# A change to a kernel

A Trainium2 kernel in Tile for eight cores. Each change is traced through the code before it is run; then its result is given, and at the end why.

## The inputs

From the reference program:

~~~python
kernel_name = 'mk_sandwich_d1_jaxref_r4_e4b3e1'
~~~

The reference program's inputs, by name, type and shape, before any split over the cores:

~~~text
L0_attn_x: bfloat16 [8, 512, 256]
L0_attn_W_qkv: bfloat16 [768, 256]
L0_attn_W_o: bfloat16 [256, 256]
L0_attn_W_LTM: bfloat16 [16, 16, 16]
L0_attn_V_gs: bfloat16 [16]
L0_attn_V_T0: bfloat16 [16]
L0_attn_beta_tau: bfloat16 [16]
L0_attn_beta_gm: bfloat16 [16]
L0_attn_C_ch: bfloat16 [16]
L0_attn_gamma: bfloat16 [16]
L0_attn_alpha_ppd: bfloat16 [1]
L0_attn_IC_threshold: bfloat16 [1]
L0_ffn_W_fc: bfloat16 [1024, 256]
L0_ffn_W_proj: bfloat16 [256, 1024]
~~~

## The kernel

This version passes the check below.

~~~python
import ml_dtypes
import numpy as np
from concourse import mybir
F32, F16, BF16 = mybir.dt.float32, mybir.dt.float16, mybir.dt.bfloat16
ALU = mybir.AluOpType
ACT = mybir.ActivationFunctionType
EPS = 1e-5
SCALE = 256.0
def input_shard_spec():
    eight = ("core_a", "core_b", "hbm")
    return {"L0_attn_x": (eight, None, None), "L0_ffn_W_fc": (eight, None), "L0_ffn_W_proj": (None, eight)}
def _spike_thresholds(beta=0.9, threshold=1.0, steps=5):
    f = np.float32
    def count(y):
        mem, n = f(0), 0
        for _ in range(steps):
            reset = f(1.0) if mem - f(threshold) > 0 else f(0.0)
            mem = f(f(f(beta) * mem) + y) - f(reset * f(threshold))
            n += int(mem - f(threshold) > 0)
        return n
    res = []
    for k in range(1, steps + 1):
        lo, hi = f(0), f(4)
        while True:
            mid = f((np.float64(lo) + np.float64(hi)) / 2)
            if mid <= lo or mid >= hi:
                break
            if count(mid) >= k:
                hi = mid
            else:
                lo = mid
        res.append(float(lo))
    return res
def _constants():
    p = np.arange(128)
    eye = np.eye(128)
    blk = (p[:, None] // 16 == p[None, :] // 16).astype(np.float64)
    perm = np.zeros((128, 128))
    perm[p, (p % 16) * 8 + p // 16] = 1
    ind = (p[:, None] % 16 == np.arange(16)[None, :]).astype(np.float64)
    mh = (p[:, None] // 16 == np.arange(8)[None, :]).astype(np.float64)
    sel = np.zeros((128, 4, 128))
    for g in range(2):
        sel[g * 8 + p % 8, g, p] = 1
        sel[g * 8 + p // 16, 2 + g, p] = 1
    cb = np.concatenate([eye, eye - blk / 16, blk / 16, perm, ind, mh], 1)
    dl, h = np.meshgrid(np.arange(4), np.arange(8), indexing="ij")
    me = ((p[:, None, None] // 8 % 4 == dl) & (p[:, None, None] % 8 == h)).reshape(128, 32)
    ch = np.concatenate([eye, np.repeat(me, 16, axis=1), mh], 1)
    cen = (np.eye(256) - 1 / 256).reshape(2, 128, 256).transpose(1, 0, 2).reshape(128, 512)
    return (cb.astype(ml_dtypes.bfloat16), sel[:16].reshape(16, 512).astype(ml_dtypes.bfloat16),
            ch.astype(np.float16), cen.astype(np.float16))
def kernel(tc, ins, outs):
    nc = tc.nc
    x_in, out = ins["L0_attn_x"], outs[0]
    theta = _spike_thresholds()
    cb_np, sel_np, ch_np, cen_np = _constants()
    cb_d = nc.inline_tensor(cb_np, name="const_bf")
    sel_d = nc.inline_tensor(sel_np, name="const_sel")
    ch_d = nc.inline_tensor(ch_np, name="const_fp")
    cen_d = nc.inline_tensor(cen_np, name="const_cen")
    v, s, pe, gp = nc.vector, nc.scalar, nc.tensor, nc.gpsimd
    E = mybir.EngineType
    with (
        tc.sbuf_pool(name="res", bufs=1) as res,
        tc.sbuf_pool(name="wk", bufs=3) as wk,
        tc.sbuf_pool(name="w2", bufs=2) as w2,
        tc.sbuf_pool(name="w4", bufs=4) as w4,
    ):
      with (
        tc.psum_pool(name="pev", bufs=2) as pev,
        tc.psum_pool(name="ps", bufs=2) as ps,
        tc.psum_pool(name="py", bufs=1) as py,
      ):
        s.preload_act_table_set("natural_log_exp_and_others")
        def T(shape, dt, name):
            return res.tile(shape, dt, name=name)
        def bank(name="sm", dt=F32, shape=None):
            return (py if name[0] == "y" else ps).tile([128] + list(shape or [512]), dt, name=name)
        def ev():
            return pev.tile([128, 2, 512], F32, name="ev")
        zz = T([128, 512], BF16, "zz")
        v.memset(zz[:], 0.0)
        xb = T([128, 4, 256], BF16, "xb")
        xv = x_in[:, :, :].rearrange("o (c j) d -> c (o j) d", j=4)
        wqkv = T([128, 6, 256], BF16, "wqkv")
        wqv = ins["L0_attn_W_qkv"][:, :].rearrange("(b p) d -> p b d", p=128)
        cb = T([128, cb_np.shape[1]], BF16, "cb")
        selt = T([16, 512], BF16, "selt")
        ch = T([128, ch_np.shape[1]], F16, "ch")
        cen = T([128, 2, 256], F16, "cen")
        wn = T([128, 2, 16], BF16, "wn")
        pr = [T([16, 4], BF16, f"pr{i}") for i in range(2)]
        wo = T([128, 2, 256], BF16, "wo")
        wfl = T([128, 4, 128], BF16, "wfl")
        def param(eng, i):
            n = ["V_gs", "V_T0", "beta_tau", "C_ch", "beta_gm", "gamma", "alpha_ppd", "IC_threshold"][i]
            src = ins["L0_attn_" + n][:].rearrange("(h o) -> h o", o=1)
            eng.dma_start(out=pr[i // 4][:, i % 4 : i % 4 + 1], in_=src if i < 6 else src.broadcast_to([16, 1]))
        nc.sync.dma_start(out=xb[:, 0:2], in_=xv[:, 0:2])
        s.dma_start(out=xb[:, 2:4], in_=xv[:, 2:4])
        gp.dma_start(out=wn[:], in_=ins["L0_attn_W_LTM"][:, :, :].rearrange("(g h) d e -> (h d) g e", g=2))
        nc.sync.dma_start(out=wqkv[:, 2:6], in_=wqv[:, 2:6])
        param(gp, 2)
        param(s, 0)
        nc.sync.dma_start(out=cb[:], in_=cb_d[:, :])
        param(gp, 3)
        param(s, 1)
        nc.sync.dma_start(out=selt[:], in_=sel_d[:, :])
        nc.sync.dma_start(out=ch[:], in_=ch_d[:, :])
        param(gp, 4)
        param(gp, 5)
        nc.sync.dma_start(out=wqkv[:, 0:2], in_=wqv[:, 0:2])
        param(nc.sync, 6)
        param(nc.sync, 7)
        nc.sync.dma_start(out=wfl[:, 0:2], in_=ins["L0_ffn_W_fc"][:, :].rearrange("p (b d) -> p b d", b=2))
        nc.sync.dma_start(out=wfl[:, 2:4], in_=ins["L0_ffn_W_proj"][:, :].rearrange("(b p) d -> p b d", p=128))
        nc.sync.dma_start(out=wo[:], in_=ins["L0_attn_W_o"][:, :].rearrange("(b p) d -> p b d", p=128))
        nc.sync.dma_start(out=cen[:], in_=cen_d[:, :].rearrange("p (k d) -> p k d", k=2))
        identb, mcen, j16, permc, ind, mhb = (
            cb[:, 0:128], cb[:, 128:256], cb[:, 256:384], cb[:, 384:512], cb[:, 512:528], cb[:, 528:536])
        sel = selt[:].rearrange("p (q m) -> p q m", q=4)
        identh, mexp, mhh = ch[:, 0:128], ch[:, 128:640], ch[:, 640:648]
        XR = T([128, 4, 2, 4, 4, 4, 8], F16, "XR")
        S = T([128, 8, 514], F16, "S")
        rd = T([128, 4, 2, 16], F16, "rd")
        rp = T([128, 5, 2, 16], F32, "rp")
        rc4 = T([128, 2, 4, 4, 128], F32, "rc4")
        every = [T([128, 8, 256], BF16, f"every{j}") for j in range(4)]
        mine = [T([128, 256], BF16, f"mine{j}") for j in range(4)]
        wfp = T([128, 4, 128], F16, "wfp")
        wfT8 = T([128, 8, 512], F16, "wfT8")
        cc_ctx = tc.collective(replica_groups=[list(range(8))], shared_outs=[e[:] for e in every] + [wfT8[:]], sems=5)
        cc = cc_ctx.__enter__()
        order = tc.manual_schedule(engines={E.PE, E.DVE, E.Activation, E.Pool})
        order.__enter__()
        gp.memset(S[:, :, 0:1], 0.0)
        gp.memset(rd[:, 3], 1.0)
        gp.memset(rp[:, 0], 1.0)
        def rstd_of(var, name, n, eps=EPS, scale=1.0):
            t = w2.tile([128, n], F32, name="ln_" + name)
            s.activation(t[:], var, ACT.Ln, bias=eps, scale=scale)
            r = w2.tile([128, n], F32, name="rs_" + name)
            s.activation(r[:], t[:], ACT.Exp, scale=-0.5)
            return r
        def warm(n):
            w = bank("y1")
            for _ in range(n):
                pe.matmul(w[:], zz[:, 0:128], zz[:], start=True, stop=True)
        warm(9)
        st1 = T([128, 4, 6], F32, "st1")
        mv1 = T([128, 4, 2], F32, "mv1")
        rs1 = [None, None]
        for h in range(2):
            for j in (2 * h, 2 * h + 1):
                v.bn_stats(st1[:, j, :], xb[:, j, :])
            for j in (2 * h, 2 * h + 1):
                v.bn_aggr(mv1[:, j, :], st1[:, j, :])
            rs1[h] = rstd_of(mv1[:, 2 * h : 2 * h + 2, 1], "l1", 2)
        wqT = T([128, 2, 256], F16, "wqT")
        wkT = T([128, 2, 256], F16, "wkT")
        wvT = T([128, 2, 2, 16, 8], F16, "wvT")
        tk = bank(shape=[2, 256])
        for kt in range(2):
            for g in range(2):
                pe.matmul(tk[:, kt, g * 128 : (g + 1) * 128], wqkv[:, 2 + g, kt * 128 : (kt + 1) * 128], mcen, start=True, stop=True)
        s.copy(wkT[:], tk[:])
        bd = T([128, 2, 8, 16], BF16, "bd")
        for g in range(2):
            gp.tensor_tensor(
                bd[:, g], mhb.unsqueeze(2).broadcast_to([128, 8, 16]), wn[:, g].unsqueeze(1).broadcast_to([128, 8, 16]), op=ALU.mult)
        gp.memset(XR[:].rearrange("p j g q l m h -> p (j g q l m h)").bitcast(mybir.dt.uint32), 0)
        xn = T([128, 4, 256], F16, "xn")
        xnT = T([128, 2, 4, 128], F16, "xnT")
        tps = []
        for h in range(2):
            tps.append(py.tile([128, 2, 2, 128], F16, name=f"y{h}"))
            for j in (2 * h, 2 * h + 1):
                v.tensor_scalar(xn[:, j, :], xb[:, j, :], mv1[:, j, 0:1], rs1[h][:, j % 2 : j % 2 + 1], op0=ALU.subtract, op1=ALU.mult)
                for kt in range(2):
                    pe.transpose(tps[h][:, kt, j % 2, :], xn[:, j, kt * 128 : (kt + 1) * 128], identh)
            s.copy(xnT[:, :, 2 * h : 2 * h + 2, :], tps[h][:])
            if h == 0:
                tv = bank(dt=BF16, shape=[4, 128])
                for kt in range(2):
                    for g in range(2):
                        pe.transpose(tv[:, kt * 2 + g, :], wqkv[:, 4 + g, kt * 128 : (kt + 1) * 128], identb)
        s.copy(wvT[:].rearrange("p k g d h -> p (k g) d h"), tv[:].rearrange("p k (h d) -> p k d h", h=8))
        nm1 = T([128, 4], F32, "nm1")
        mh32 = T([128, 8], F32, "mh32")
        gp.tensor_copy(mh32[:], mhb)
        def per_head(dst, t):
            for i in range(4):
                pe.matmul(dst[:, i // 2, (i % 2) * 8 : (i % 2) * 8 + 4], sel[:, i, :], t[:], start=True, stop=True)
        pv_ps = bank(shape=[6, 16])
        pe.matmul(pv_ps[:, 0:2, :], permc, wn[:], start=True, stop=True)
        for g in range(2):
            pe.matmul(pv_ps[:, 2 + g, :], bd[:, g].rearrange("p h e -> p (h e)"), ind, start=True, stop=True)
        per_head(pv_ps[:, 4:6, :], pr[0])
        pvs = T([128, 6, 16], F32, "pvs")
        v.tensor_copy(pvs[:, 0:4], pv_ps[:, 0:4])
        v.tensor_copy(pvs[:, 4:6].rearrange("p a (b i) -> p a b i", i=8)[:, :, :, 0:4], pv_ps[:, 4:6].rearrange("p a (b i) -> p a b i", i=8)[:, :, :, 0:4])
        pv = pvs[:, 0:4, :]
        prm = pvs[:, 4:6, :].rearrange("p a (b i) -> p (a b) i", i=8)
        def project(lhs, t):
            for kt in range(2):
                pe.matmul(t, lhs(kt), xnT[:, kt].rearrange("p j c -> p (j c)"), start=kt == 0, stop=kt == 1)
        q16 = [T([128, 512], F16, f"q16_{g}") for g in range(2)]
        k16 = [T([128, 512], F16, f"k16_{g}") for g in range(2)]
        v16 = [T([128, 512], F16, f"v16_{g}") for g in range(2)]
        qz = [T([128, 4, 128], F16, f"qz_{g}") for g in range(2)]
        ksq = [T([128, 512], BF16, f"ksq_{g}") for g in range(2)]
        kps = [None, None]
        def k_proj(g):
            kps[g] = bank(f"y{g}")
            project(lambda kt: wkT[:, kt, g * 128 : (g + 1) * 128], kps[g][:])
            s.activation(ksq[g][:], kps[g][:], ACT.Square)
        def v_proj(g):
            vp = bank()
            project(lambda kt: wvT[:, kt, g].rearrange("p d h -> p (d h)"), vp[:])
            return vp
        def q_proj(g):
            qp = bank()
            project(lambda kt: wqT[:, kt, g * 128 : (g + 1) * 128], qp[:])
            s.copy(q16[g][:], qp[:])
        def q_zero(g):
            gp.tensor_copy(qz[g][:].rearrange("p j c -> p (j c)"), q16[g][:])
            gp.memset(qz[g][:, :, 0:1], 0.0)
        def k_rstd(g):
            kv = bank()
            pe.matmul(kv[:], j16, ksq[g][:], start=True, stop=True)
            kl = w2.tile([128, 512], F32, name="kl")
            s.activation(kl[:], kv[:], ACT.Ln, bias=EPS)
            s.activation(kl[:], kl[:], ACT.Exp, scale=-0.5)
            return kl
        def k_norm(g, kl):
            v.tensor_tensor(k16[g][:], kps[g][:], kl[:], op=ALU.mult)
        def b16(ap):
            return ap.broadcast_to([128, 4, 16])
        def b2(i):
            return prm[:, 2:4, i : i + 1].broadcast_to([128, 2, 16])
        def bb(i):
            return prb[:, :, i : i + 1].broadcast_to([128, 2, 16])
        k_proj(0)
        dv = T([128, 4, 1], F32, "dv")
        v.tensor_tensor(dv[:], prm[:, :, 0:1], prm[:, :, 1:2], op=ALU.subtract)
        V4 = T([128, 4, 16], F32, "V4")
        v.tensor_tensor(V4[:], pv, b16(dv[:]), op=ALU.add)
        ab = T([128, 4, 16], F32, "ab")
        v.scalar_tensor_tensor(ab[:], V4[:], -1.0, V4[:], op0=ALU.mult, op1=ALU.max)
        s.activation(ab[:], ab[:], ACT.Exp, scale=-1.0)
        s.activation(ab[:], ab[:], ACT.Ln, bias=1.0)
        nbt = T([128, 4, 1], F32, "nbt")
        v.reciprocal(nbt[:], prm[:, :, 3:4])
        v.scalar_tensor_tensor(nbt[:], prm[:, :, 2:3], -1.0, nbt[:], op0=ALU.mult, op1=ALU.mult)
        wB = T([128, 2, 16], F16, "wB")
        XW = T([128, 2, 16, 8], F16, "XW")
        gp.tensor_scalar(wB[:], pv[:, 2:4, :], SCALE, None, op0=ALU.mult)
        gp.tensor_tensor(
            XW[:].rearrange("p g d h -> p (g d) h"), wB[:].rearrange("p g d -> p (g d)").unsqueeze(2).broadcast_to([128, 32, 8]),
            mhh.unsqueeze(1).broadcast_to([128, 32, 8]), op=ALU.mult)
        gp.tensor_scalar(nm1[:], mv1[:, :, 0], -1.0, None, op0=ALU.mult)
        vp0 = v_proj(0)
        v.tensor_copy(v16[0][:], vp0[:])
        kl0 = k_rstd(0)
        sp = T([128, 4, 16], F32, "sp")
        v.scalar_tensor_tensor(sp[:], V4[:], 0.0, ab[:], op0=ALU.max, op1=ALU.add)
        lnr = T([128, 4, 16], F32, "lnr")
        v.tensor_tensor(lnr[:], sp[:], b16(nbt[:]), op=ALU.mult)
        for j in range(3):
            s.activation(rd[:, j], lnr[:, 0:2], ACT.Exp, scale=float(3 - j))
        XE = T([128, 2, 4, 32, 16], F16, "XE")
        def build_xe(g, a, b):
            m = slice(a * 8, b * 8)
            n = (b - a) * 8
            v.tensor_tensor(
                XE[:, g, :, m],
                mexp.rearrange("p (m e) -> p m e", e=16)[:, m].unsqueeze(1).broadcast_to([128, 4, n, 16]),
                rd[:, :, g].unsqueeze(2).broadcast_to([128, 4, n, 16]),
                op=ALU.mult,
            )
        pb_ps = bank(shape=[2, 16])
        per_head(pb_ps, pr[1])
        prb = T([128, 2, 4], F32, "prb")
        v.tensor_copy(prb[:], pb_ps[:, 1].rearrange("p (b i) -> p b i", i=8)[:, :, 0:4])
        warm(6)
        sg = T([128, 2, 16], F32, "sg")
        v.tensor_tensor(sg[:], V4[:, 2:4], sp[:, 2:4], op=ALU.subtract)
        th = T([128, 2, 16], F32, "th")
        v.tensor_tensor(th[:], sp[:, 2:4], b2(2), op=ALU.mult)
        v.tensor_tensor(th[:], th[:], bb(3), op=ALU.subtract)
        v.tensor_tensor(th[:], th[:], bb(2), op=ALU.mult)
        v.tensor_single_scalar(th[:], th[:], 30.0, op=ALU.min)
        build_xe(0, 0, 1)
        s.activation(rp[:, 4], lnr[:, 2:4], ACT.Exp, scale=4.0)
        s.activation(sg[:], sg[:], ACT.Exp)
        s.activation(th[:], th[:], ACT.Exp, scale=2.0)
        for w in (1, 2, 3):
            s.activation(rp[:, w], lnr[:, 2:4], ACT.Exp, scale=float(w))
        def build_rc4(g, dl):
            src = rp[:, 4, g].rearrange("p (q l) -> p q l", l=4)[:, :, dl : dl + 1].broadcast_to([128, 4, 128])
            if g == 0:
                gp.tensor_copy(rc4[:, g, dl], src)
            else:
                s.copy(rc4[:, g, dl], src)
            gp.memset(rc4[:, g, dl, :, 0:1], 0.0)
        for dl in range(3):
            build_rc4(0, dl)
        tq = bank(dt=BF16, shape=[2, 256])
        for kt in range(2):
            for g in range(2):
                pe.transpose(tq[:, kt, g * 128 : (g + 1) * 128], wqkv[:, g, kt * 128 : (kt + 1) * 128], identb)
        k_norm(0, kl0)
        build_xe(0, 1, 4)
        y16 = [T([128, 512], F16, f"y16_{g}") for g in range(2)]
        ys, ves, Us, Gs, rs_, qks = [None] * 2, {}, {}, {}, {}, {}
        def expand(u):
            g, dl = divmod(u, 4)
            ves[u] = wk.tile([128, 4, 512], F16, name="ve")
            Us[u] = wk.tile([128, 4, 512], F16, name="U")
            for i in range(2):
                e = ev()
                for j in range(4):
                    for q in (2 * i, 2 * i + 1):
                        pe.matmul(
                            e[:, q % 2, j * 128 : (j + 1) * 128],
                            XE[q * 32 : (q + 1) * 32, g, j, dl * 8 : (dl + 1) * 8].rearrange("p h e -> p (h e)"),
                            v16[g][q * 32 : (q + 1) * 32, j * 128 : (j + 1) * 128],
                            start=True, stop=True)
                s.copy(ves[u][:, 2 * i : 2 * i + 2, :], e[:])
        def outer(u, i, eng):
            pair = slice(2 * i, 2 * i + 2)
            eng.tensor_tensor(
                Us[u][:, pair, :], ves[u][:, pair, :], k16[u // 4][:].unsqueeze(1).broadcast_to([128, 2, 512]), op=ALU.mult)
        def state_mm(u):
            P = bank()
            for j in range(4):
                pe.matmul(P[:].rearrange("p (q c) -> p q c", q=4), identh, Us[u][:, :, j * 128 : (j + 1) * 128], start=j == 0, stop=j == 3)
            return P
        def scan(u, P):
            g, dl = divmod(u, 4)
            v.tensor_tensor_scan(S[:, u, 1:513], rc4[:, g, dl].rearrange("p q c -> p (q c)"), P[:], 0.0, op0=ALU.mult, op1=ALU.add)
        def query(u):
            g = u // 4
            G = Gs[u] = wk.tile([128, 4, 4, 128], F16, name="G")
            v.tensor_tensor(
                G[:], S[:, u, 0:512].rearrange("p (q c) -> p q c", q=4).unsqueeze(2).broadcast_to([128, 4, 4, 128]),
                qz[g][:].unsqueeze(1).broadcast_to([128, 4, 4, 128]), op=ALU.mult)
        def lag_qk(g, l, eng):
            n = (4 - l) * 128
            qk = qks[g, l] = wk.tile([128, 512], F16, name="qk")
            eng.tensor_tensor(qk[:, 0:n], q16[g][:, l * 128 : 512], k16[g][:, 0:n], op=ALU.mult)
        def lag_z(g, l):
            n = (4 - l) * 128
            z = bank()
            pe.matmul(z[:, 0:n], XB[:, l, g].rearrange("p d h -> p (d h)"), qks[g, l][:, 0:n], start=True, stop=True)
            z16 = wk.tile([128, 512], F16, name="z16")
            s.copy(z16[:, 0:n], z[:, 0:n])
            rs_[g, l] = z16
        def lag_r(g, l):
            n = (4 - l) * 128
            r16 = wk.tile([128, 512], F16, name="r16")
            v.tensor_tensor(r16[:, 0:n], rs_[g, l][:, 0:n], v16[g][:, 0:n], op=ALU.mult)
            rs_[g, l] = r16
        def lag_acc(g, l):
            pe.matmul(ys[g][:, l * 128 : 512], identh, rs_[g, l][:, 0 : 512 - l * 128], start=False, stop=False, skip_group_check=True)
        def open_y(g):
            ys[g] = bank(f"y{g}")
            pe.matmul(ys[g][:], XW[:, g].rearrange("p d h -> p (d h)"), q16[g][:], start=True, stop=False, skip_group_check=True)
        def readout(u):
            g, dl = divmod(u, 4)
            for j in range(4):
                for q in range(4):
                    pe.matmul(
                        ys[g][q * 32 : (q + 1) * 32, j * 128 : (j + 1) * 128],
                        XR[:, j, g, q, dl].rearrange("p m h -> p (m h)"),
                        Gs[u][:, q, j, :], start=False, stop=dl == 3, skip_group_check=True)
        expand(0)
        warm(6)
        s.copy(wqT[:], tq[:])
        q_proj(0)
        q_zero(0)
        outer(0, 0, v)
        gb = T([128, 2, 1], F32, "gb")
        v.scalar_tensor_tensor(gb[:], prb[:, :, 0:1], SCALE, prb[:, :, 1:2], op0=ALU.mult, op1=ALU.mult)
        cf = T([128, 2, 16], F32, "cf")
        v.tensor_tensor(cf[:], sp[:, 2:4], sg[:], op=ALU.mult)
        v.tensor_scalar_add(th[:], th[:], 1.0)
        v.reciprocal(th[:], th[:])
        outer(0, 1, v)
        expand(1)
        v.tensor_scalar(th[:], th[:], -2.0, 1.0, op0=ALU.mult, op1=ALU.add)
        v.tensor_tensor(cf[:], cf[:], gb[:].broadcast_to([128, 2, 16]), op=ALU.mult)
        v.tensor_tensor(cf[:], cf[:], th[:], op=ALU.mult)
        CR = T([128, 5, 2, 16], F32, "CR")
        v.tensor_tensor(CR[:], rp[:], cf[:].unsqueeze(1).broadcast_to([128, 5, 2, 16]), op=ALU.mult)
        XB = T([128, 4, 2, 16, 8], F16, "XB")
        def build_xr():
            v.tensor_tensor(
                XR[:].rearrange("p j g q l m h -> p (j g q) (l m) h")[:, :, 0:16:5, :],
                CR[:, 1:5].rearrange("p w g (q l) -> p (w g q) l", l=4).unsqueeze(3).broadcast_to([128, 32, 4, 8]),
                mhh.unsqueeze(1).unsqueeze(1).broadcast_to([128, 32, 4, 8]), op=ALU.mult)
        def build_xb(hs):
            for h in hs:
                s.activation(
                    XB[:].rearrange("p l g d h -> p (l g d) h")[:, :, h], CR[:, 0:4].rearrange("p l g d -> p (l g d)"),
                    ACT.Copy, scale=mh32[:, h : h + 1])
        woT = T([128, 2, 256], F16, "woT")
        wop = T([128, 4, 16, 8], F16, "wop")
        def wo_t():
            to = bank(shape=[2, 256])
            for g in range(2):
                for b in range(2):
                    pe.matmul(to[:, g, :], wop[:, b * 2 + g].rearrange("p d h -> p (d h)"), cen[:, b, :], start=b == 0, stop=b == 1)
            s.copy(woT[:], to[:])
        def ffn_weights():
            tf = bank(dt=BF16, shape=[4, 128])
            for b in range(4):
                pe.transpose(tf[:, b, :], wfl[:, b, :], identb)
            s.copy(wfp[:], tf[:])
            inc = cc.remote_dma_broadcast_einops(
                wfT8[:], wfp[:].rearrange("p b f -> p (b f)"), remote_sem=cc.sems[4], repeat="R p f -> S p R f")
            cc.wait_inc(cc.sems[4], inc, acquire=[wfT8[:]])
        z_at = {2: [(0, 0)], 3: [(0, 1)], 4: [(0, 2), (0, 3)], 5: [(1, 0)], 6: [(1, 1), (1, 2), (1, 3)]}
        for u in range(8):
            P = state_mm(u)
            if u == 0:
                k_proj(1)
            scan(u, P)
            if u == 0:
                build_xr()
                build_xe(1, 0, 1)
            if u == 1:
                k_norm(1, kl1)
            if u < 7:
                outer(u + 1, 0, gp)
                outer(u + 1, 1, v)
            for gl in z_at.get(u - 1, ()):
                lag_r(*gl)
            query(u)
            if u == 0:
                build_xe(1, 1, 4)
            if u == 0:
                vp1 = v_proj(1)
                s.copy(v16[1][:], vp1[:])
                build_rc4(0, 3)
            for gl in z_at.get(u, ()):
                lag_z(*gl)
            for gl in z_at.get(u + 1, ()):
                lag_qk(*gl, gp)
            if u < 6:
                expand(u + 2)
            if u < 4:
                build_rc4(1, u)
            if u == 0:
                kl1 = k_rstd(1)
            if u == 1:
                q_proj(1)
                build_xb(range(8))
                open_y(0)
            if u == 2:
                q_zero(1)
                ffn_weights()
            if u == 4:
                gp.tensor_copy(wop[:], wo[:].rearrange("p b (g h d) -> p (b g) d h", g=2, h=8))
            if u == 5:
                open_y(1)
            if u == 6:
                wo_t()
            for gl in z_at.get(u - 1, ()):
                lag_acc(*gl)
            if u > 0:
                readout(u - 1)
            if u == 5:
                s.activation(y16[0][:], ys[0][:], ACT.Copy, scale=1.0 / SCALE)
        readout(7)
        for h in range(2):
            s.activation(y16[1][:, h * 256 : (h + 1) * 256], ys[1][:, h * 256 : (h + 1) * 256], ACT.Copy, scale=1.0 / SCALE)
        order.__exit__(None, None, None)
      with (
        tc.psum_pool(name="pa", bufs=4) as pa,
        tc.psum_pool(name="ph", bufs=2) as ph,
        tc.psum_pool(name="pb", bufs=2) as pb,
      ):
        order = tc.manual_schedule(engines={E.PE})
        order.__enter__()
        w8 = wfT8[:].rearrange("p r (b f) -> p r b f", b=4)
        st = [{} for _ in range(4)]
        def sumsq(src, name, bias=None):
            a = w4.tile([128, 1], F32, name="ss" + name)
            junk = w4.tile([128, 256], F16, name="junk")
            s.activation(junk[:], src, ACT.Square, bias=0.0 if bias is None else bias, accum_out=a[:])
            return a
        def t0(j):
            op = st[j]["op"] = pa.tile([128, 256], F32, name="pa")[:]
            for g in range(2):
                pe.matmul(op, y16[g][:, j * 128 : (j + 1) * 128], woT[:, g, :], start=g == 0, stop=g == 1)
            st[j]["rs"] = rstd_of(sumsq(op, "a")[:], f"a{j}", 1, scale=1 / 256)
        def t1(j):
            x2 = st[j]["x2"] = w4.tile([128, 256], F32, name="x2")
            v.scalar_tensor_tensor(x2[:], st[j]["op"], st[j]["rs"][:], xb[:, j, :], op0=ALU.mult, op1=ALU.add)
            st[j]["rsb"] = rstd_of(sumsq(x2[:], "b", nm1[:, j : j + 1])[:], f"b{j}", 1, scale=1 / 256)
        def t2(j):
            xf = w4.tile([128, 256], F16, name="xf")
            tp = pb.tile([128, 2, 256], F16, name="pb")[:, :, 0:128]
            v.tensor_scalar(xf[:], st[j]["x2"][:], mv1[:, j, 0:1], st[j]["rsb"][:], op0=ALU.subtract, op1=ALU.mult)
            for kt in range(2):
                pe.transpose(tp[:, kt, :], xf[:, kt * 128 : (kt + 1) * 128], identh)
            xfT = st[j]["xfT"] = w4.tile([128, 2, 128], F16, name="xfT")
            s.copy(xfT[:], tp)
        def t3(j):
            h16 = st[j]["h16"] = w4.tile([128, 8, 128], F16, name="h16")
            hr = w4.tile([128, 8, 128], F16, name="hr")
            for half in range(2):
                hp = ph.tile([128, 4, 128], F32, name="ph")
                sl = slice(4 * half, 4 * half + 4)
                for f in range(4):
                    for kt in range(2):
                        pe.matmul(hp[:, f, :], w8[:, 4 * half + f, kt, :], st[j]["xfT"][:, kt, :], start=kt == 0, stop=kt == 1)
                s.activation(hr[:, sl], hp[:], ACT.Relu)
                v.tensor_tensor(h16[:, sl], hr[:, sl], hr[:, sl], op=ALU.mult)
        def t4(j):
            yp = pb.tile([128, 2, 128], F32, name="pb")
            for dk in range(2):
                for f in range(8):
                    pe.matmul(yp[:, dk, :], w8[:, f, 2 + dk, :], st[j]["h16"][:, f, :], start=f == 0, stop=f == 7)
            yf = st[j]["yf"] = w4.tile([128, 256], F16, name="yf")
            s.copy(yf[:], yp[:].rearrange("p k c -> p (k c)"))
        def t5(j):
            cnt = st[j]["cnt"] = pa.tile([128, 256], F32, name="pa")[:]
            cmp = w4.tile([128, 5, 256], F16, name="cmp")
            acc = w4.tile([128, 2, 256], F16, name="acc")
            def spike(k):
                v.tensor_single_scalar(cmp[:, k], st[j]["yf"][:], theta[k], op=ALU.is_gt)
            spike(0)
            spike(1)
            gp.tensor_tensor(acc[:, 0], cmp[:, 0], cmp[:, 1], op=ALU.add)
            spike(2)
            spike(3)
            v.tensor_tensor(acc[:, 1], cmp[:, 2], cmp[:, 3], op=ALU.add)
            spike(4)
            for n, t in enumerate((acc[:, 1], cmp[:, 4], acc[:, 0])):
                for dk in range(2):
                    pe.matmul(cnt, t[:, dk * 128 : (dk + 1) * 128], cen[:, dk, :], start=n + dk == 0, stop=n + dk == 3)
        def t6(j):
            rsc = rstd_of(sumsq(st[j]["cnt"], "c")[:], f"c{j}", 1, eps=25.0 * EPS, scale=1 / 256)
            v.scalar_tensor_tensor(mine[j][:], st[j]["cnt"], rsc[:], st[j]["x2"][:], op0=ALU.mult, op1=ALU.add)
            st[j]["inc"] = cc.remote_dma_broadcast_einops(every[j][:], mine[j][:], remote_sem=cc.sems[j], repeat="R p f -> S p R f")
        for j in range(4):
            t0(j)
        w = ph.tile([128, 512], F32, name="ph")
        for _ in range(10):
            pe.matmul(w[:], zz[:, 0:128], zz[:], start=True, stop=True)
        stages = (t1, t2, t3, t4, t5, t6)
        for step in range(len(stages) + 3):
            for j in range(4):
                if 0 <= step - j < len(stages):
                    stages[step - j](j)
        order.__exit__(None, None, None)
        ov = out[:, :, :].rearrange("r (c j) d -> c j r d", j=4)
        for j in range(4):
            cc.wait_inc(cc.sems[j], st[j]["inc"], acquire=[every[j][:]])
        cc_ctx.__exit__(None, None, None)
        for j in range(4):
            nc.sync.dma_start(out=ov[:, j], in_=every[j][:])
~~~

## The check

Each version is built for the chip and then run in the instruction-level simulator with its race detector on. The run must end, and the outputs must be finite and agree with the reference within bounds. A version can fail by a data race, a semaphore race, a deadlock, NaN or inf, wrong values, a read of memory that it has not written, or a refusal by the build. The simulator fills memory that was never written with NaN and refuses most reads of bytes that still belong to an earlier tile. Tile gives a tile its slot at its first write; tiles of one tag take their slots in the order in which the code first writes them, while other ready work may be reordered; a deadlock over slots is found when the kernel is built. The race detector takes semaphore waits and drains, with what follows from them, as order. Queue order serves between TensorE's matmuls and transposes, except in the row-tile case below; on another engine it does not order a compute instruction's write after an earlier compute instruction's read, whatever the distance. It also counts as data races, when nothing orders them, two engines on one PSUM bank and 32-partition quadrant, reads included; two matmuls from different row tiles of one tiling mode into one bank and quadrant; and two Pool instructions in which different Q7 cores both read or both write the same 16 partitions, the cores being counted from each operand's start partition. A wait on an engine's compute instruction covers its earlier compute instructions. Most reads of SBUF or PSUM bytes last written under another tensor's name are refused, padding included.

## Change 1, to the kernel above

~~~diff
--- before.py
+++ after.py
@@ -69,14 +69,16 @@
     ):
       with (
         tc.psum_pool(name="pev", bufs=2) as pev,
-        tc.psum_pool(name="ps", bufs=2) as ps,
+        tc.psum_pool(name="pp", bufs=2) as pp,
+        tc.psum_pool(name="ps", bufs=1) as ps,
         tc.psum_pool(name="py", bufs=1) as py,
       ):
         s.preload_act_table_set("natural_log_exp_and_others")
         def T(shape, dt, name):
             return res.tile(shape, dt, name=name)
         def bank(name="sm", dt=F32, shape=None):
-            return (py if name[0] == "y" else ps).tile([128] + list(shape or [512]), dt, name=name)
+            pool = {"sm": ps, "P": pp, "y": py, "ev": pev}[name]
+            return pool.tile([128] + list(shape or [512]), dt, name=name)
         def ev():
             return pev.tile([128, 2, 512], F32, name="ev")
         zz = T([128, 512], BF16, "zz")
@@ -144,9 +146,9 @@
             s.activation(r[:], t[:], ACT.Exp, scale=-0.5)
             return r
         def warm(n):
-            w = bank("y1")
+            w = ev()
             for _ in range(n):
-                pe.matmul(w[:], zz[:, 0:128], zz[:], start=True, stop=True)
+                pe.matmul(w[:, 0], zz[:, 0:128], zz[:], start=True, stop=True)
         warm(9)
         st1 = T([128, 4, 6], F32, "st1")
         mv1 = T([128, 4, 2], F32, "mv1")
@@ -174,21 +176,19 @@
         xnT = T([128, 2, 4, 128], F16, "xnT")
         tps = []
         for h in range(2):
-            tps.append(py.tile([128, 2, 2, 128], F16, name=f"y{h}"))
+            tps.append(bank("P", F16, [2, 2, 128]))
             for j in (2 * h, 2 * h + 1):
                 v.tensor_scalar(xn[:, j, :], xb[:, j, :], mv1[:, j, 0:1], rs1[h][:, j % 2 : j % 2 + 1], op0=ALU.subtract, op1=ALU.mult)
                 for kt in range(2):
                     pe.transpose(tps[h][:, kt, j % 2, :], xn[:, j, kt * 128 : (kt + 1) * 128], identh)
             s.copy(xnT[:, :, 2 * h : 2 * h + 2, :], tps[h][:])
             if h == 0:
-                tv = bank(dt=BF16, shape=[4, 128])
+                tv = bank("ev", BF16, [4, 128])
                 for kt in range(2):
                     for g in range(2):
                         pe.transpose(tv[:, kt * 2 + g, :], wqkv[:, 4 + g, kt * 128 : (kt + 1) * 128], identb)
         s.copy(wvT[:].rearrange("p k g d h -> p (k g) d h"), tv[:].rearrange("p k (h d) -> p k d h", h=8))
         nm1 = T([128, 4], F32, "nm1")
-        mh32 = T([128, 8], F32, "mh32")
-        gp.tensor_copy(mh32[:], mhb)
         def per_head(dst, t):
             for i in range(4):
                 pe.matmul(dst[:, i // 2, (i % 2) * 8 : (i % 2) * 8 + 4], sel[:, i, :], t[:], start=True, stop=True)
@@ -212,27 +212,28 @@
         ksq = [T([128, 512], BF16, f"ksq_{g}") for g in range(2)]
         kps = [None, None]
         def k_proj(g):
-            kps[g] = bank(f"y{g}")
+            kps[g] = bank("y")
             project(lambda kt: wkT[:, kt, g * 128 : (g + 1) * 128], kps[g][:])
             s.activation(ksq[g][:], kps[g][:], ACT.Square)
-        def v_proj(g):
-            vp = bank()
+        def v_proj(g, name):
+            vp = bank(name)
             project(lambda kt: wvT[:, kt, g].rearrange("p d h -> p (d h)"), vp[:])
             return vp
-        def q_proj(g):
-            qp = bank()
+        def q_proj(g, name):
+            qp = bank(name)
             project(lambda kt: wqT[:, kt, g * 128 : (g + 1) * 128], qp[:])
             s.copy(q16[g][:], qp[:])
         def q_zero(g):
             gp.tensor_copy(qz[g][:].rearrange("p j c -> p (j c)"), q16[g][:])
             gp.memset(qz[g][:, :, 0:1], 0.0)
-        def k_rstd(g):
-            kv = bank()
+        def k_var(g, name):
+            kv = bank(name)
             pe.matmul(kv[:], j16, ksq[g][:], start=True, stop=True)
             kl = w2.tile([128, 512], F32, name="kl")
             s.activation(kl[:], kv[:], ACT.Ln, bias=EPS)
+            return kl
+        def k_exp(kl):
             s.activation(kl[:], kl[:], ACT.Exp, scale=-0.5)
-            return kl
         def k_norm(g, kl):
             v.tensor_tensor(k16[g][:], kps[g][:], kl[:], op=ALU.mult)
         def b16(ap):
@@ -260,15 +261,21 @@
             XW[:].rearrange("p g d h -> p (g d) h"), wB[:].rearrange("p g d -> p (g d)").unsqueeze(2).broadcast_to([128, 32, 8]),
             mhh.unsqueeze(1).broadcast_to([128, 32, 8]), op=ALU.mult)
         gp.tensor_scalar(nm1[:], mv1[:, :, 0], -1.0, None, op0=ALU.mult)
-        vp0 = v_proj(0)
+        vp0 = v_proj(0, "P")
+        tq = bank(dt=BF16, shape=[2, 256])
+        for kt in range(2):
+            for g in range(2):
+                pe.transpose(tq[:, kt, g * 128 : (g + 1) * 128], wqkv[:, g, kt * 128 : (kt + 1) * 128], identb)
         v.tensor_copy(v16[0][:], vp0[:])
-        kl0 = k_rstd(0)
+        v.tensor_copy(wqT[:], tq[:])
+        kl0 = k_var(0, "P")
         sp = T([128, 4, 16], F32, "sp")
         v.scalar_tensor_tensor(sp[:], V4[:], 0.0, ab[:], op0=ALU.max, op1=ALU.add)
         lnr = T([128, 4, 16], F32, "lnr")
         v.tensor_tensor(lnr[:], sp[:], b16(nbt[:]), op=ALU.mult)
         for j in range(3):
             s.activation(rd[:, j], lnr[:, 0:2], ACT.Exp, scale=float(3 - j))
+        k_exp(kl0)
         XE = T([128, 2, 4, 32, 16], F16, "XE")
         def build_xe(g, a, b):
             m = slice(a * 8, b * 8)
@@ -283,15 +290,15 @@
         per_head(pb_ps, pr[1])
         prb = T([128, 2, 4], F32, "prb")
         v.tensor_copy(prb[:], pb_ps[:, 1].rearrange("p (b i) -> p b i", i=8)[:, :, 0:4])
-        warm(6)
+        warm(3)
         sg = T([128, 2, 16], F32, "sg")
         v.tensor_tensor(sg[:], V4[:, 2:4], sp[:, 2:4], op=ALU.subtract)
         th = T([128, 2, 16], F32, "th")
         v.tensor_tensor(th[:], sp[:, 2:4], b2(2), op=ALU.mult)
         v.tensor_tensor(th[:], th[:], bb(3), op=ALU.subtract)
+        build_xe(0, 0, 1)
         v.tensor_tensor(th[:], th[:], bb(2), op=ALU.mult)
         v.tensor_single_scalar(th[:], th[:], 30.0, op=ALU.min)
-        build_xe(0, 0, 1)
         s.activation(rp[:, 4], lnr[:, 2:4], ACT.Exp, scale=4.0)
         s.activation(sg[:], sg[:], ACT.Exp)
         s.activation(th[:], th[:], ACT.Exp, scale=2.0)
@@ -304,12 +311,8 @@
             else:
                 s.copy(rc4[:, g, dl], src)
             gp.memset(rc4[:, g, dl, :, 0:1], 0.0)
-        for dl in range(3):
+        for dl in range(4):
             build_rc4(0, dl)
-        tq = bank(dt=BF16, shape=[2, 256])
-        for kt in range(2):
-            for g in range(2):
-                pe.transpose(tq[:, kt, g * 128 : (g + 1) * 128], wqkv[:, g, kt * 128 : (kt + 1) * 128], identb)
         k_norm(0, kl0)
         build_xe(0, 1, 4)
         y16 = [T([128, 512], F16, f"y16_{g}") for g in range(2)]
@@ -365,7 +368,7 @@
         def lag_acc(g, l):
             pe.matmul(ys[g][:, l * 128 : 512], identh, rs_[g, l][:, 0 : 512 - l * 128], start=False, stop=False, skip_group_check=True)
         def open_y(g):
-            ys[g] = bank(f"y{g}")
+            ys[g] = bank("y")
             pe.matmul(ys[g][:], XW[:, g].rearrange("p d h -> p (d h)"), q16[g][:], start=True, stop=False, skip_group_check=True)
         def readout(u):
             g, dl = divmod(u, 4)
@@ -376,10 +379,12 @@
                         XR[:, j, g, q, dl].rearrange("p m h -> p (m h)"),
                         Gs[u][:, q, j, :], start=False, stop=dl == 3, skip_group_check=True)
         expand(0)
-        warm(6)
-        s.copy(wqT[:], tq[:])
-        q_proj(0)
+        warm(3)
+        q_proj(0, "P")
         q_zero(0)
+        k_proj(1)
+        expand(1)
+        vp1 = v_proj(1, "sm")
         outer(0, 0, v)
         gb = T([128, 2, 1], F32, "gb")
         v.scalar_tensor_tensor(gb[:], prb[:, :, 0:1], SCALE, prb[:, :, 1:2], op0=ALU.mult, op1=ALU.mult)
@@ -388,23 +393,21 @@
         v.tensor_scalar_add(th[:], th[:], 1.0)
         v.reciprocal(th[:], th[:])
         outer(0, 1, v)
-        expand(1)
         v.tensor_scalar(th[:], th[:], -2.0, 1.0, op0=ALU.mult, op1=ALU.add)
         v.tensor_tensor(cf[:], cf[:], gb[:].broadcast_to([128, 2, 16]), op=ALU.mult)
         v.tensor_tensor(cf[:], cf[:], th[:], op=ALU.mult)
         CR = T([128, 5, 2, 16], F32, "CR")
         v.tensor_tensor(CR[:], rp[:], cf[:].unsqueeze(1).broadcast_to([128, 5, 2, 16]), op=ALU.mult)
         XB = T([128, 4, 2, 16, 8], F16, "XB")
+        gp.tensor_tensor(
+            XB[:].rearrange("p l g d h -> p (l g d) h"),
+            CR[:, 0:4].rearrange("p l g d -> p (l g d)").unsqueeze(2).broadcast_to([128, 128, 8]),
+            mhh.unsqueeze(1).broadcast_to([128, 128, 8]), op=ALU.mult)
         def build_xr():
             v.tensor_tensor(
                 XR[:].rearrange("p j g q l m h -> p (j g q) (l m) h")[:, :, 0:16:5, :],
                 CR[:, 1:5].rearrange("p w g (q l) -> p (w g q) l", l=4).unsqueeze(3).broadcast_to([128, 32, 4, 8]),
                 mhh.unsqueeze(1).unsqueeze(1).broadcast_to([128, 32, 4, 8]), op=ALU.mult)
-        def build_xb(hs):
-            for h in hs:
-                s.activation(
-                    XB[:].rearrange("p l g d h -> p (l g d) h")[:, :, h], CR[:, 0:4].rearrange("p l g d -> p (l g d)"),
-                    ACT.Copy, scale=mh32[:, h : h + 1])
         woT = T([128, 2, 256], F16, "woT")
         wop = T([128, 4, 16, 8], F16, "wop")
         def wo_t():
@@ -421,58 +424,63 @@
             inc = cc.remote_dma_broadcast_einops(
                 wfT8[:], wfp[:].rearrange("p b f -> p (b f)"), remote_sem=cc.sems[4], repeat="R p f -> S p R f")
             cc.wait_inc(cc.sems[4], inc, acquire=[wfT8[:]])
-        z_at = {2: [(0, 0)], 3: [(0, 1)], 4: [(0, 2), (0, 3)], 5: [(1, 0)], 6: [(1, 1), (1, 2), (1, 3)]}
+        z_at = {1: [(0, 0)], 2: [(0, 1)], 3: [(0, 2), (0, 3)], 4: [(1, 0), (1, 3)], 5: [(1, 1), (1, 2)]}
+        Ps = {0: state_mm(0)}
+        s.copy(v16[1][:], vp1[:])
+        expand(2)
+        kl1 = k_var(1, "sm")
+        outer(1, 0, v)
         for u in range(8):
-            P = state_mm(u)
+            if u < 7:
+                if u == 0:
+                    outer(1, 1, v)
+                Ps[u + 1] = state_mm(u + 1)
+            if u > 0:
+                for gl in z_at.get(u - 2, ()):
+                    lag_acc(*gl)
+            if u == 1:
+                k_exp(kl1)
+                k_norm(1, kl1)
+            scan(u, Ps[u])
             if u == 0:
-                k_proj(1)
-            scan(u, P)
-            if u == 0:
-                build_xr()
                 build_xe(1, 0, 1)
-            if u == 1:
-                k_norm(1, kl1)
-            if u < 7:
-                outer(u + 1, 0, gp)
-                outer(u + 1, 1, v)
+            if u < 6:
+                outer(u + 2, 0, gp)
+                outer(u + 2, 1, v)
             for gl in z_at.get(u - 1, ()):
                 lag_r(*gl)
             query(u)
             if u == 0:
+                build_xr()
                 build_xe(1, 1, 4)
-            if u == 0:
-                vp1 = v_proj(1)
-                s.copy(v16[1][:], vp1[:])
-                build_rc4(0, 3)
+            if u == 1:
+                open_y(0)
+            if 1 <= u <= 4:
+                readout(u - 1)
+            if u < 5:
+                expand(u + 3)
             for gl in z_at.get(u, ()):
                 lag_z(*gl)
             for gl in z_at.get(u + 1, ()):
                 lag_qk(*gl, gp)
-            if u < 6:
-                expand(u + 2)
-            if u < 4:
-                build_rc4(1, u)
             if u == 0:
-                kl1 = k_rstd(1)
+                q_proj(1, "sm")
             if u == 1:
-                q_proj(1)
-                build_xb(range(8))
-                open_y(0)
-            if u == 2:
                 q_zero(1)
                 ffn_weights()
+            if 2 <= u < 6:
+                build_rc4(1, u - 2)
             if u == 4:
                 gp.tensor_copy(wop[:], wo[:].rearrange("p b (g h d) -> p (b g) d h", g=2, h=8))
             if u == 5:
+                s.activation(y16[0][:], ys[0][:], ACT.Copy, scale=1.0 / SCALE)
+                wo_t()
                 open_y(1)
+                readout(4)
             if u == 6:
-                wo_t()
-            for gl in z_at.get(u - 1, ()):
-                lag_acc(*gl)
-            if u > 0:
-                readout(u - 1)
-            if u == 5:
-                s.activation(y16[0][:], ys[0][:], ACT.Copy, scale=1.0 / SCALE)
+                readout(5)
+            if u == 7:
+                readout(6)
         readout(7)
         for h in range(2):
             s.activation(y16[1][:, h * 256 : (h + 1) * 256], ys[1][:, h * 256 : (h + 1) * 256], ACT.Copy, scale=1.0 / SCALE)
@@ -502,12 +510,12 @@
             st[j]["rsb"] = rstd_of(sumsq(x2[:], "b", nm1[:, j : j + 1])[:], f"b{j}", 1, scale=1 / 256)
         def t2(j):
             xf = w4.tile([128, 256], F16, name="xf")
-            tp = pb.tile([128, 2, 256], F16, name="pb")[:, :, 0:128]
+            tp = pb.tile([128, 2, 128], F16, name="pb")
             v.tensor_scalar(xf[:], st[j]["x2"][:], mv1[:, j, 0:1], st[j]["rsb"][:], op0=ALU.subtract, op1=ALU.mult)
             for kt in range(2):
                 pe.transpose(tp[:, kt, :], xf[:, kt * 128 : (kt + 1) * 128], identh)
             xfT = st[j]["xfT"] = w4.tile([128, 2, 128], F16, name="xfT")
-            s.copy(xfT[:], tp)
+            v.tensor_copy(xfT[:], tp[:])
         def t3(j):
             h16 = st[j]["h16"] = w4.tile([128, 8, 128], F16, name="h16")
             hr = w4.tile([128, 8, 128], F16, name="hr")
@@ -518,12 +526,12 @@
                     for kt in range(2):
                         pe.matmul(hp[:, f, :], w8[:, 4 * half + f, kt, :], st[j]["xfT"][:, kt, :], start=kt == 0, stop=kt == 1)
                 s.activation(hr[:, sl], hp[:], ACT.Relu)
-                v.tensor_tensor(h16[:, sl], hr[:, sl], hr[:, sl], op=ALU.mult)
+                (v if half else gp).tensor_tensor(h16[:, sl], hr[:, sl], hr[:, sl], op=ALU.mult)
         def t4(j):
             yp = pb.tile([128, 2, 128], F32, name="pb")
             for dk in range(2):
-                for f in range(8):
-                    pe.matmul(yp[:, dk, :], w8[:, f, 2 + dk, :], st[j]["h16"][:, f, :], start=f == 0, stop=f == 7)
+                for n, f in enumerate((4, 5, 6, 7, 0, 1, 2, 3)):
+                    pe.matmul(yp[:, dk, :], w8[:, f, 2 + dk, :], st[j]["h16"][:, f, :], start=n == 0, stop=n == 7)
             yf = st[j]["yf"] = w4.tile([128, 256], F16, name="yf")
             s.copy(yf[:], yp[:].rearrange("p k c -> p (k c)"))
         def t5(j):
@@ -537,11 +545,12 @@
             gp.tensor_tensor(acc[:, 0], cmp[:, 0], cmp[:, 1], op=ALU.add)
             spike(2)
             spike(3)
+            spike(4)
             v.tensor_tensor(acc[:, 1], cmp[:, 2], cmp[:, 3], op=ALU.add)
-            spike(4)
-            for n, t in enumerate((acc[:, 1], cmp[:, 4], acc[:, 0])):
+            v.tensor_tensor(acc[:, 1], acc[:, 1], cmp[:, 4], op=ALU.add)
+            for n in (1, 0):
                 for dk in range(2):
-                    pe.matmul(cnt, t[:, dk * 128 : (dk + 1) * 128], cen[:, dk, :], start=n + dk == 0, stop=n + dk == 3)
+                    pe.matmul(cnt, acc[:, n, dk * 128 : (dk + 1) * 128], cen[:, dk, :], start=n == 1 and dk == 0, stop=n == 0 and dk == 1)
         def t6(j):
             rsc = rstd_of(sumsq(st[j]["cnt"], "c")[:], f"c{j}", 1, eps=25.0 * EPS, scale=1 / 256)
             v.scalar_tensor_tensor(mine[j][:], st[j]["cnt"], rsc[:], st[j]["x2"][:], op0=ALU.mult, op1=ALU.add)
@@ -551,11 +560,10 @@
         w = ph.tile([128, 512], F32, name="ph")
         for _ in range(10):
             pe.matmul(w[:], zz[:, 0:128], zz[:], start=True, stop=True)
-        stages = (t1, t2, t3, t4, t5, t6)
-        for step in range(len(stages) + 3):
-            for j in range(4):
-                if 0 <= step - j < len(stages):
-                    stages[step - j](j)
+        for f, j in (
+            (t1, 0), (t1, 1), (t2, 0), (t1, 2), (t2, 1), (t1, 3), (t3, 0), (t2, 2), (t3, 1), (t2, 3), (t4, 0), (t3, 2), (t4, 1),
+            (t5, 0), (t3, 3), (t6, 0), (t4, 2), (t5, 1), (t6, 1), (t4, 3), (t5, 2), (t6, 2), (t5, 3), (t6, 3)):
+            f(j)
         order.__exit__(None, None, None)
         ov = out[:, :, :].rearrange("r (c j) d -> c j r d", j=4)
         for j in range(4):
~~~

### Trace

1. The hunks, in order.
 - Pools: `ps` drops from bufs=2 to bufs=1. A new `pp` with bufs=2 appears. `bank` now picks its pool by exact name through a dict, with default `"sm"`.
 - `warm` writes an `ev` tile. `tps` goes to tag `P` and `tv` to tag `ev`. `mh32` is removed.
 - `k_proj` and `open_y` share one tag `y`. `v_proj` and `q_proj` take a pool name. `k_rstd` is split into `k_var` and `k_exp`.
 - `tq` and the `wqT` copy move up, the copy going to DVE. `build_xe(0,0,1)` and `rc4(0,3)` move.
 - `k_proj(1)`, `expand(1)` and `vp1` come before the loop. `XB` is built by one Pool multiply.
 - The main loop is re-pipelined: `Ps[u+1]` is computed ahead of `scan(u)`, and the `z_at` table is shifted.
 - Tail: `t2` copies on DVE, `t3` squares half on Pool, `t4` and `t5` change their summation order, and the stage order becomes an explicit list.

2. PSUM space. `pev` holds 2 slots of [2,512] F32, which is 4 banks. `pp` takes 2, `ps` 1 and `py` 1, for a total of 8. The Trainium skill's PSUM page gives 8 banks per partition, so the first phase fits. In the tail `pa` 4, `ph` 2 and `pb` 2 also make 8.

3. Which tiles land in which tag? Every call of `bank` has to be read.
 - Tag `P`: `tps[0]`, `tps[1]`, `vp0`, `kv` of `k_var(0)`, `qp` of `q_proj(0)`.
 - Tag `y`: `kps[0]`, `kps[1]`, `ys[0]`, `ys[1]`.
 - Tag `sm` by explicit name or by default: `tk`, `pv_ps`, `tq`, `pb_ps`, `vp1`, `kv` of `k_var(1)`, `qp` of `q_proj(1)`, every `z`, `tf`, `to`.
 - `state_mm` contains `P = bank()`. The hunks headed `-304,12 +311,8` and `-365,7 +368,7` both end and start at offset +3, so nothing between them changed, and `state_mm` lies there. Its default name is `"sm"`, so all eight `Ps` tiles take the single `sm` slot, not `pp`.

4. Tag `y`, one slot. `kps[0]` is last read by `k_norm(0, kl0)`, before `k_proj(1)`. `kps[1]` is last read by `k_norm(1, kl1)` at u=1, before `open_y(0)`. `ys[0]` is last read by the `y16[0]` activation at u=5, which precedes `open_y(1)`. The last `lag_acc` for g=0 comes at the top of u=5 (`z_at[3]`), before that activation. No accessor follows its successor's first write.

5. Tag `ev`. The tiles are warm, `tv`, warm, two of `expand(0)`, warm, two of `expand(1)`, and so on. `tv` is copied to `wvT` before the fourth tile. A warm tile is followed in its slot by a 32-row expand matmul with no reader between. Is that a row-tile race? The warm matmul uses K=128 and the expand K=32, which are not row tiles of one tiling mode, so queue order on TensorE stands. `pv_ps` already mixes a K=128 write and a K=16 write in one bank.

6. Tag `sm` before the loop. `vp1` is written, then `Ps = {0: state_mm(0)}` needs the slot, while the reader `s.copy(v16[1][:], vp1[:])` comes later in the code. Is that a cycle? ACT reaches that copy after the `expand(1)` copies and needs nothing from `state_mm(0)`, so PE merely waits. Next, `k_var(1, "sm")` needs `Ps[0]` released by `scan(0)`. DVE must first run `outer(1,0,v)` and `outer(1,1,v)`, which need `ves[1]` and `k16[0]`; both exist. `scan(0)` therefore runs and `kv` gets the slot. `Ps[1]` follows once the Ln in `k_var` has read `kv`; on ACT it stands behind only the `expand(2)` copies. This much proceeds.

7. Tag `sm` in u=0, continued. After `Ps[1] = state_mm(1)`, the next `sm` tile in code order is `qp` of `q_proj(1, "sm")` at the end of u=0. Its matmul needs `Ps[1]` released. The only reader of `Ps[1]` is `scan(1, Ps[1])`, in u=1.
 - In u=1 DVE has `k_norm(1, kl1)` before `scan(u, Ps[u])`.
 - `k_norm(1, kl1)` reads `kl1` after `k_exp(kl1)`, an ACT instruction issued under `if u == 1:`.
 - On ACT the instruction `s.copy(q16[g][:], qp[:])` from `q_proj(1)` in u=0 stands before `k_exp(kl1)`.
 - That copy reads `qp`, whose matmul is still waiting for the slot.

8. Can any of those links be relaxed? `order = tc.manual_schedule(engines={E.PE, E.DVE, E.Activation, E.Pool})` is still open here, and it keeps each of these engines in code order. ACT therefore cannot hoist `k_exp(kl1)` over the copy, and DVE cannot hoist `scan(1)` over `k_norm(1)`. Tiles of one tag are first written in code order, and `ps` has bufs=1, so `qp` has no other slot. The chain is closed: `qp` matmul → `scan(1)` → `k_norm(1)` → `k_exp(kl1)` → `s.copy(q16[1])` → `qp` matmul.

9. Remaining places, briefly.
 - `ve`, `U` and `G` have 3 slots. `expand(3)` at u=0 follows `outer(0)`. `outer(3)` at u=1 follows `state_mm(0)`. `query(3)` follows `readout(0)` of u=1. All are in order.
 - `z16` and `r16` hold at most two live tiles each.
 - `XE` for g=1 is complete in u=0, before `expand(4)` at u=1. `rc4(1,0)` is built at u=2, before `scan(4)`.
 - `XB` on Pool reads only SBUF (`CR`, `mhh`), with shapes [128,128,8]. `t3` on Pool reads `hr` in SBUF.
 - `t5`: `acc[:, 1]` becomes cmp2+cmp3+cmp4, and four matmuls add both halves with the start flag on the first, so the sum is the same. `t4` sums the same eight terms.
 - The stage list runs each stage once per j and after its producer.

10. Weighing. The values, operands and shapes hold up, and no race is seen. One fault is certain on every schedule the manual order allows: `state_mm` left on the single-slot `sm` tag puts `Ps[1]` in front of `q_proj(1)`, and releasing it depends on ACT work queued behind that projection's own copy. The forecast is a slot deadlock, found when the kernel is built.

Verdict before the run: it deadlocks (chance of passing: 4 in 100).

### Result

The version deadlocked.

~~~text
concourse.bass_interp.DeadlockException: Deadlock detected!
Tile sm_491 (needed by I-492, InstMatmult from kernel.py::207) is waiting for a slot of tag 'sm' (without tag= or offset=, a tile's tag is its name) of pool 'ps' (bufs=1); all of that tag's slots are held by sm_454.
If the tiles on a line above must be live at the same time, raise bufs= for their tag or give some of them another tag.
Core 0, ins I-493, InstMatmult from kernel.py::207 deadlocked waiting for instruction I-492, InstMatmult from kernel.py::207 to start in instruction I-493
Core 0, ins I-494, InstTensorCopy from kernel.py::225 deadlocked waiting for instruction I-493, InstMatmult from kernel.py::207 to complete in instruction I-494
Core 0, ins I-496, InstMatmult from kernel.py::341 deadlocked waiting for instruction I-492, InstMatmult from kernel.py::207 to start in instruction I-496
Core 0, ins I-496, InstMatmult from kernel.py::341 deadlocked waiting for instruction I-493, InstMatmult from kernel.py::207 to start in instruction I-496
Core 0, ins I-497, InstMatmult from kernel.py::341 deadlocked waiting for instruction I-496, InstMatmult from kernel.py::341 to start in instruction I-497
Core 0, ins I-498, InstMatmult from kernel.py::341 deadlocked waiting for instruction I-497, InstMatmult from kernel.py::341 to start in instruction I-498
Core 0, ins I-499, InstMatmult from kernel.py::341 deadlocked waiting for instruction I-492, InstMatmult from kernels/tile
~~~

## Trying a fix

Steps 7 and 8 found this fault. In the message, sm_491 is `qp` of `q_proj(1, "sm")`; I-492 and I-493 are its matmuls and I-494 its copy. The holder sm_454 is `Ps[1]`. `P = bank()` must use the two-slot tag `P`.

~~~diff
--- before.py
+++ after.py
@@ -337,5 +337,5 @@
                 Us[u][:, pair, :], ves[u][:, pair, :], k16[u // 4][:].unsqueeze(1).broadcast_to([128, 2, 512]), op=ALU.mult)
         def state_mm(u):
-            P = bank()
+            P = bank("P")
             for j in range(4):
                 pe.matmul(P[:].rearrange("p (q c) -> p q c", q=4), identh, Us[u][:, :, j * 128 : (j + 1) * 128], start=j == 0, stop=j == 3)
~~~

`Ps[u + 1]` then needs only the slot freed by `scan(u - 1)`, issued one iteration earlier, and `Ps[0]` and `Ps[1]` follow `kv` and `qp`. On `sm`, every later tile is read by an ACT copy or Ln that waits for nothing behind it. PSUM stays at 8 banks. The remaining risk is a race or wrong values hidden by the build failure, perhaps warm matmuls beside 32-row expands; none was found, so passing is likely. Chance of passing: 88 in 100.

The patched version passed the check.

The run confirms that `P = bank("P")` cures the deadlock and that nothing it hid fails the check; the patched version was not run on a chip. It adds no order and gives up no part of the change. No hunk was tested alone. The cause's "must use" is too strong: placing `q_proj(1, "sm")` after `scan(1, Ps[1])` would also break this ring, though that was not run. The forecast's "needs only" holds for slots; the matmuls also need their `U` tile.

## Why change 1 failed

A tile waits while all slots of its tag are held; the message states this rule. Before the change `sm` had two slots, and `scan(u, P)` ran in the same trip as `state_mm(u)`, with only `k_proj(1)` between them at u=0. `q_proj(1)` came after `scan(1)`, so no state tile waiting for its scan stood in front of that projection.

On a chip. The build stops while the instructions are being ordered, so no program exists and nothing reaches a chip.

The trace in hindsight. Steps 3, 7 and 8 decided it, and they hold. Step 8 took code order from the name `manual_schedule`, whose body is not printed; the deadlock agrees with it. The message supports step 6's reading that `vp1`, `Ps[0]` and `kv` get their slot, since the wait is at the `qp` tile. Step 5's statement on warm and expand tiles rested on a guess about tiling modes. The failing build stopped before any race check, but the patched version passed with those lines.

To carry over. When a change cuts a tag's `bufs`, adds tiles to the tag or computes a tile further ahead of its reader, list every tile in that tag, default-named ones included, and follow, engine by engine in code order, what must run before each holder's last reader.
